# A change to a kernel

A Trainium2 kernel in raw Bass. Each change is traced through the code before it is run; then its result is given, and at the end why.

## The inputs

The reference program's inputs, by name, type and shape:

~~~text
x: float32 [128, 128, 256]
adj: int32 [128, 128, 128]
L0_gnn_ln1_g: float32 [256]
L0_gnn_ln1_b: float32 [256]
L0_gnn_ln2_g: float32 [256]
L0_gnn_ln2_b: float32 [256]
L0_gnn_wq: float32 [256, 256]
L0_gnn_bq: float32 [256]
L0_gnn_wk: float32 [256, 256]
L0_gnn_bk: float32 [256]
L0_gnn_wv: float32 [256, 256]
L0_gnn_bv: float32 [256]
L0_gnn_wo: float32 [256, 256]
L0_gnn_bo: float32 [256]
L0_gnn_w1: float32 [256, 1024]
L0_gnn_b1: float32 [1024]
L0_gnn_w2: float32 [1024, 256]
L0_gnn_b2: float32 [256]
L1_gnn_Wq: float32 [2, 128, 256]
L1_gnn_bq: float32 [2, 128]
L1_gnn_Wk: float32 [2, 128, 256]
L1_gnn_bk: float32 [2, 128]
L1_gnn_Wc: float32 [2, 256, 256]
L1_gnn_ln_g: float32 [2, 256]
L1_gnn_ln_b: float32 [2, 256]
~~~

## The kernel

This version passes the check below. Parts that the changes do not touch are left out, as marked.

~~~python
import math
from contextlib import ExitStack
import concourse.bass as bass
from concourse import mybir
F32, F16, BF16, I32 = mybir.dt.float32, mybir.dt.float16, mybir.dt.bfloat16, mybir.dt.int32
ALU, ACT, AX = mybir.AluOpType, mybir.ActivationFunctionType, mybir.AxisListType
P = 128
D = 256
KC = D // P
H, HD = 8, 32
FF = 4 * D
FC = FF // P
B = 4
R = B * P
# ... lines 15 to 19 left out
RING = 3
W_SCALE = 256.0
QK_SCALE = W_SCALE * W_SCALE
# ... lines 23 to 32 stand in the diff
          "C1.k-4", "Q.v1+0", "C1.ex-4", "C1.xW-4", "M.mT-1", "C1.PT-4", "A.exp0+0", "M.up0-1",
          "Q.v0+0", "M.up1-1", "A.PT0+0", "N.xT+1", "M.up2-1"]
VECTOR = ["A.PT1-1", "C0.S-3", "C0.max-3", "Q.q0+0", "A.S3-1", "A.max3-1", "A.AV0-1", "M.lo6-2",
          "Q.q1+0", "A.PT2-1", "A.AV1-1", "Q.k1+0", "A.AV2-1", "A.PT3-1", "C1.xT-4", "A.AV3-1",
          "Q.mA+0", "A.oT-1", "C0.PV-3", "M.x2-2", "A.wo-1", "A.st-1", "A.S0+0", "C1.S-4",
          "C1.max-4", "A.xh-1", "A.max0+0", "N.st+1", "Q.v1+0", "M.mT-1", "A.S1+0", "N.xh+1",
          "C1.PV-4", "M.lo0-1", "A.max1+0", "Q.v0+0", "M.mC-2", "N.xT+1", "A.PT0+0", "M.lo2-1",
          "C1.st-4", "C0.xT-2", "A.S2+0", "C0.st-3", "C1.xh-4", "M.lo4-1", "Q.k0+1", "C0.xh-3",
# ... lines 41 to 47 stand in the diff
    NG = x.shape[0] // B
    x_dram = x.rearrange("(g t b) p d -> g t p b d", t=2, b=B)
    adj_dram = adj.rearrange("(g t b) p k -> g t p b k", t=2, b=B)
    out_dram = out.rearrange("(g t b) p d -> g t p b d", t=2, b=B)
    with ExitStack() as ctx:
        def sb(name, shape, dt=F32):
            return ctx.enter_context(nc.sbuf_tensor(name, shape, dt))
        def sem(name):
            return ctx.enter_context(nc.semaphore(name))
        ident = sb("ident", [P, P])
        wqk_h, wqk_l = sb("wqk_h", [P, KC, 2 * D], F16), sb("wqk_l", [P, KC, 2 * D], F16)
        wv_h, wv_l = sb("wv_h", [P, KC, D], F16), sb("wv_l", [P, KC, D], F16)
        wo_h, wo_l = sb("wo_h", [P, KC, D], F16), sb("wo_l", [P, KC, D], F16)
        w1_h, w1_l = sb("w1_h", [P, KC, FF], F16), sb("w1_l", [P, KC, FF], F16)
        w2_h, w2_l = sb("w2_h", [P, FC, D], F16), sb("w2_l", [P, FC, D], F16)
        cqk_h, cqk_l = sb("cqk_h", [P, L, KC, 2 * P], F16), sb("cqk_l", [P, L, KC, 2 * P], F16)
        cw_h, cw_l = sb("cw_h", [P, L, KC, D], F16), sb("cw_l", [P, L, KC, D], F16)
# ... lines 65 to 67 left out
        b1_col = sb("b1_col", [P, FC])
# ... lines 69 to 78 left out
        xhat = area[:, 2048:3072].rearrange("p (b d) -> p b d", b=B)
        o_rows = xhat
        x1 = area[:, 3072:4096].rearrange("p (b d) -> p b d", b=B)
        x2 = area[:, 4096:5120].rearrange("p (b d) -> p b d", b=B)
        xhatN = area[:, 5120:6144].rearrange("p (b d) -> p b d", b=B)
# ... lines 84 to 86 left out
        raw_w1 = area[:, 2048:4096].rearrange("p (c n) -> p c n", c=KC)
        raw_w2 = area[:, 4096:6144].rearrange("p (c n) -> p c n", c=FC)
        raw_cqk = area[:, 6144:7168].rearrange("p (l w n) -> p l w n", l=L, w=2)
# ... lines 90 to 95 stand in the diff
        v_h, v_l = sb("v_h", [P, B, H, VW], F16), sb("v_l", [P, B, H, VW], F16)
        rot_h, rot_l = sb("rot_h", [P, KC, R], F16), sb("rot_l", [P, KC, R], F16)
        hid_h, hid_l = sb("hid_h", [P, RING, R], F16), sb("hid_l", [P, RING, R], F16)
        cT_h, cT_l = sb("cT_h", [P, KC, R], F16), sb("cT_l", [P, KC, R], F16)
        cq, ck = sb("cq", [P, R]), sb("ck", [P, R])
        cs = sb("cs", [P, L, B, P])
        xh3, x3 = sb("xh3", [P, B, D]), sb("x3", [P, B, D])
        bv_rep = xh3[:, 0, :].rearrange("p (c n) -> p c n", c=KC)
        cb_rep = xh3[:, 1, :].rearrange("p (c n) -> p c n", c=KC)
# ... lines 105 to 115 left out
        ps = ctx.enter_context(nc.psum_tensor("ps", [P, 8, 512], F32))
        psA = ps[:, 0:2, :]
        psUp = ps[:, 3, :]
        psQ = (ps[:, 2, :], ps[:, 3, :])
        psM = ps[:, 4:6, :]
        psC = ps[:, 6:8, :]
        psA_rows = psA.rearrange("p c (b d) -> p (c b) d", d=D)
        psM_rows = psM.rearrange("p c (b d) -> p (c b) d", d=D)
        psC_rows = psC.rearrange("p c (b d) -> p (c b) d", d=D)
        psA_heads = psA.rearrange("p c (h k) -> p (c h) k", k=P)
# ... lines 126 to 128 left out
        ld_raw = [sem(f"ld_raw{n}") for n in range(4)]
        ld_ln, ld_vec = sem("ld_ln"), sem("ld_vec")
        const_ok = sem("const_ok")
        prep_pe = sem("prep_pe")
        prep_act = sem("prep_act")
        prep_dve = sem("prep_dve")
        ld_x = [sem(f"ld_x{n}") for n in range(2)]
        ld_adjA, ld_adjC = sem("ld_adjA"), sem("ld_adjC")
        st_out = sem("st_out")
        stk = sem("stk")
        STK = 12 * 16
# ... lines 140 to 151 stand in the diff
        a_gelu, a_hi = sem("a_gelu"), sem("a_hi")
        a_cT, a_cq, a_ck, a_cW = (each_layer("a_" + n) for n in ("cT", "cq", "ck", "cW"))
        a_cexp, a_cPT = each_layer("a_cexp"), each_layer("a_cPT")
        d_xT = sem("d_xT")
        d_mt, d_mA, d_mC = sem("d_mt"), sem("d_mA"), sem("d_mC")
        d_S, d_max, d_nb = sem("d_S"), sem("d_max"), sem("d_nb")
        d_PT, d_rec, d_o, d_oT, d_x1 = (sem("d_" + n) for n in ("PT", "rec", "o", "oT", "x1"))
        d_mT, d_lo, d_x2 = (sem("d_" + n) for n in ("mT", "lo", "x2"))
        d_cT, d_cS, d_cmax, d_cnb = (each_layer("d_" + n) for n in ("cT", "cS", "cmax", "cnb"))
        d_crec, d_csc, d_cy = (each_layer("d_" + n) for n in ("crec", "csc", "cy"))
        d_st, d_mv, d_xh = ([sem(f"{n}{k}") for k in range(4)] for n in ("d_st", "d_mv", "d_xh"))
        p_ve, p_rs = ([sem(f"{n}{k}") for k in range(4)] for n in ("p_ve", "p_rs"))
        p_xb, p_x1b, p_cW, p_lo = sem("p_xb"), sem("p_x1b"), sem("p_cW"), sem("p_lo")
        p_cg, p_c = each_layer("p_cg"), each_layer("p_c")
        def need(eng, signal, g, per, k):
            pair, odd = g
            if isinstance(pair, int):
                count = min((2 * pair + odd) * per + k, NG * per)
                if count > 0:
                    eng.wait_ge(signal, count)
            else:
                eng.wait_ge(signal, pair * (2 * per) + (odd * per + k))
        def apart(eng):
            eng.sem_inc(waited, 1)
        def need_apart(eng, signal, g, per, k):
            need(eng, signal, g, per, k)
            apart(eng)
        def mm3(pe, dst, lh, ll, rh, rl, start, stop, **kw):
            pe.matmul(dst, lh, rh, start=start, stop=False, **kw)
            pe.matmul(dst, lh, rl, start=False, stop=False, **kw)
            return pe.matmul(dst, ll, rh, start=False, stop=stop, **kw)
        def split_hidden(eng, g, c, done):
# ... lines 184 to 189 stand in the diff
                ahead = int(entry[at:])
                par = (odd + ahead) % 2
                pair = it + (odd + ahead - par) // 2
                if not isinstance(it, int) or 0 <= 2 * pair + par < NG:
                    yield (*entry[:at].split("."), (pair, par))
        def run(eng, order, iteration):
            aheads = [int(entry[-2:]) for entry in order]
            start, stop = (4 - min(aheads)) // 2, (NG - max(aheads)) // 2
# ... lines 198 to 202 left out
            for n in range(2 * stop, NG - min(aheads)):
# ... lines 204 to 234 left out
        def _(sp):
            for n, v in enumerate((ln1_g, ln1_b, ln2_g, ln2_b)):
                sp.dma_start(ln_col[:, n, :], v.rearrange("(c p) -> p c", p=P),
                             allow_slow_non_contiguous=True).then_inc(ld_ln, 16)
            def rows(dram, g):
                return dram[bass.ds(g[0], 1), g[1]].rearrange("o p b d -> p (o b) d")
            def weights():
                for n, w in enumerate((wq, wk, wv, wo)):
                    sp.dma_start(raw_qkvo[:, n], w.rearrange("(c p) n -> p c n", p=P)).then_inc(ld_raw[0], 16)
                sp.dma_start(raw_w1, w1.rearrange("(c p) n -> p c n", p=P)).then_inc(ld_raw[1], 16)
                for l in range(L):
                    sp.dma_start(raw_cqk[:, l, 0], cWq[l]).then_inc(ld_raw[3], 16)
# ... lines 247 to 255 stand in the diff
                        need_apart(sp, t_S, g, B, 0)
                        for i in range(4):
                            need_apart(sp, a_qk[i], g, 1, 1)
                            need_apart(sp, d_qk[i], g, 1, 1)
                        for slot, parts in enumerate((slice(0, 3, 2), slice(0, 4, 3), slice(1, 3, 1))):
                            for j in range(4):
                                sp.dma_start(qkS[32 * slot:32 * slot + 32, :, j],
                                             qk16[32 * j:32 * j + 32, parts]).then_inc(stk, 16)
                    elif what == "ldA":
                        need_apart(sp, d_mC, g, 1, -2)
                        need_apart(sp, d_mA, g, 1, 0)
                        sp.dma_start(adj_in[:, :, :], rows(adj_dram, g)).then_inc(ld_adjA, 16)
                    elif what == "ldC":
                        need_apart(sp, d_mA, g, 1, 3)
                        need_apart(sp, d_mC, g, 1, 0)
                        sp.dma_start(adj_in[:, :, :], rows(adj_dram, g)).then_inc(ld_adjC, 16)
                    elif what == "sto":
                        need_apart(sp, p_c[1], g, 1, 1)
                        sp.dma_start(rows(out_dram, g), x3[:, :, :]).then_inc(st_out, 16)
            weights()
            run(sp, SYNC, iteration)
            sp.wait_ge(st_out, 16 * NG)
        @block.gpsimd
        def _(pool):
            pool.memset(ident[:, :], 0.0).then_inc(const_ok, 1)
# ... lines 281 to 312 left out
            def affine(g, l, dst, src):
                need(pool, d_xh[2 + l], g, 1, 1)
                pool.tensor_tensor(dst, src, over_graphs(cg_row[:, l, :]), ALU.mult).then_inc(p_cg[l], 1)
                need(pool, p_cg[l], g, 1, 1)
                pool.tensor_tensor(dst, dst, over_graphs(cb_row[:, l, :]), ALU.add).then_inc(p_c[l], 1)
# ... lines 318 to 343 left out
        def _(act):
# ... lines 345 to 356 left out
            act.wait_ge(prep_dve, PREP_DVE)
            act.wait_ge(const_ok, 6)
            def iteration(it, odd):
# ... lines 360 to 369 stand in the diff
                        need(act, stk, g, STK, 0)
                        act.activation(qk16[:, 2 * (i // 2), i % 2, :], psQ[i % 2], ACT.Identity,
                                       bias=bqk_col[:, i:i + 1]).then_inc(a_qk[i], 1)
                    elif stage == "Q":
                        need(act, t_v[b], g, 1, 1)
                        need(act, t_AV, g, B, 0)
                        act.copy(v_h[:, 2 * b:2 * b + 2, :, 0:HD].rearrange("p b h d -> p (b h) d"),
# ... lines 377 to 382 left out
                        last.then_inc(a_exp, 1)
                    elif what[:2] == "PT" and stage == "A":
                        need(act, t_PT, g, B, b + 1)
# ... lines 386 to 397 stand in the diff
                        need(act, (d_lo, p_lo)[b % 2], g, FC // 2, b // 2)
                        act.activation(hidden[:, b % 2, :], psUp, ACT.Gelu,
                                       bias=b1_col[:, b:b + 1], scale=1.0 / W_SCALE).then_inc(a_gelu, 1)
                        need(act, a_gelu, g, FC, b + 1)
                        act.copy(hid_h[:, b % RING, :], hidden[:, b % 2, :]).then_inc(a_hi, 1)
# ... lines 403 to 411 stand in the diff
                            need(act, t_cS[1 - l], g, 1, -1 if l == 0 else 2)
                            act.activation((cq, ck)[i][:, :], psC[:, i, :], ACT.Identity,
                                           bias=cb_col[:, i, l:l + 1],
                                           scale=1.0 / W_SCALE).then_inc((a_cq, a_ck)[i][l], 1)
# ... lines 416 to 422 left out
                        elif what == "xW":
                            need(act, t_cW[l], g, 1, 1)
                            need(act, t_cPV[1 - l], g, 1, -1 if l == 0 else 2)
                            act.activation(cW, psC_rows, ACT.Copy, scale=1.0 / W_SCALE).then_inc(a_cW[l], 1)
                        elif what == "PT":
                            need(act, t_cPT[l], g, 1, 1)
                            act.copy(cs[:, l], psC_PT[l]).then_inc(a_cPT[l], 1)
            run(act, SCALAR, iteration)
        @block.vector
        def _(dve):
# ... lines 433 to 456 left out
            def norm(g, n, dst, src):
# ... lines 458 to 462 left out
                last.then_inc(d_xh[n], 1)
# ... lines 464 to 498 left out
            def iteration(it, odd):
                for stage, what, g in steps(VECTOR, it, odd):
                    b = int(what[-1]) if what[-1].isdigit() else None
                    if what == "mA":
                        need(dve, ld_adjA, g, 16, 16)
                        need(dve, d_S, g, B, 0)
# ... lines 505 to 513 left out
                    elif what == "mC":
                        need(dve, ld_adjC, g, 16, 16)
                        need(dve, d_cS[1], g, 1, -1)
                        dve.tensor_scalar(biasC[:, g[1]], adj_in[:, :, :], 0, MASKED, ALU.is_equal, ALU.mult)\
                           .then_inc(d_mC, 1)
                    elif stage == "N" and what == "st":
# ... lines 520 to 530 stand in the diff
                        need(dve, a_qk[i], g, 1, 1)
                        dve.scalar_tensor_tensor(qk16[:, 2 * (i // 2) + 1, i % 2, :], psQ[i % 2],
                                                 bqk_col[:, i:i + 1], qk16[:, 2 * (i // 2), i % 2, :],
                                                 ALU.add, ALU.subtract).then_inc(d_qk[i], 1)
                    elif stage == "Q":
                        need(dve, a_v[b], g, 1, 1)
                        dve.tensor_tensor(
# ... lines 538 to 540 left out
                            ALU.subtract).then_inc(d_v[b], 1)
                    elif stage == "A" and what[:1] == "S":
                        need(dve, t_S, g, B, b + 1)
                        need(dve, d_mA, g, 1, 1)
                        need(dve, t_PT, g, B, b - 1)
                        dve.tensor_tensor(sc[:, b % 2], psA_heads,
                                          biasA[:, b].unsqueeze(1).broadcast_to([P, H, P]),
                                          ALU.add).then_inc(d_S, 1)
                    elif stage == "A" and what[:3] == "max":
                        need(dve, d_S, g, B, b + 1)
# ... lines 551 to 554 left out
                    elif stage == "A" and what[:2] == "PT":
                        need(dve, a_PT, g, B, b + 1)
                        dve.tensor_tensor(pT16[:, b % 2, 1], psA_heads, pT16[:, b % 2, 0], ALU.subtract)\
                           .then_inc(d_PT, 1)
                    elif what[:2] == "AV":
                        need(dve, t_AV, g, B, b + 1)
# ... lines 561 to 574 stand in the diff
                        need(dve, p_xb, g, 1, 1)
                        need(dve, d_x2, g, 1, 0)
                        dve.scalar_tensor_tensor(x1, psA_rows, 1.0 / W_SCALE, xin[:, g[1]],
                                                 ALU.mult, ALU.add).then_inc(d_x1, 1)
                    elif stage == "A" and what == "st":
# ... lines 580 to 589 stand in the diff
                    elif what == "x2":
                        need(dve, t_down, g, FC, FC)
                        need(dve, p_x1b, g, 1, 1)
                        need(dve, d_cy[0], g, 1, 0)
                        dve.scalar_tensor_tensor(x2, psM_rows, 1.0 / W_SCALE, x1,
                                                 ALU.mult, ALU.add).then_inc(d_x2, 1)
                    else:
                        l = int(stage[1])
# ... lines 598 to 605 stand in the diff
                            need(dve, t_cPV[l], g, 1, 0)
                            dve.tensor_tensor(cs[:, l], psC_S, biasC[:, g[1]], ALU.add).then_inc(d_cS[l], 1)
                        elif what == "max":
                            need(dve, d_cS[l], g, 1, 1)
# ... lines 610 to 612 left out
                        elif what == "PV":
# ... lines 614 to 616 left out
                            dve.scalar_tensor_tensor(cscale[:, l], cmax[:, l], -MASKED / 10, crec[:, l],
                                                     ALU.is_lt, ALU.mult).then_inc(d_csc[l], 1)
                            need(dve, d_csc[l], g, 1, 1)
# ... lines 620 to 626 stand in the diff
                                                                cscale[:, l, b:b + 1], residual[:, b],
                                                                ALU.mult, ALU.add)
                            last.then_inc(d_cy[l], 1)
                        elif what == "st":
                            need(dve, d_cy[l], g, 1, 1)
# ... lines 632 to 636 left out
        def _(pe):
# ... lines 638 to 646 left out
            for t in range(FC):
# ... lines 648 to 652 left out
            for l in range(L):
                for w in range(2):
                    for c in range(KC):
                        pe.transpose(ps[:, 3 + l, (w * KC + c) * P:(w * KC + c + 1) * P],
                                     raw_cqk[:, l, w, c * P:(c + 1) * P], ident[:, :])
                for c in range(KC):
                    for e in range(KC):
                        last = pe.transpose(ps[:, 5 + l, c * D + e * P:c * D + (e + 1) * P],
                                            raw_cw[:, l, e, c * P:(c + 1) * P], ident[:, :])
# ... lines 662 to 672 left out
            for c in range(KC):
                last = pe.matmul(ps[:, 7, 0:D], cb_rep[:, c], cwT[:, c],
# ... lines 675 to 686 stand in the diff
                               start=(c == 0), stop=(c == KC - 1))
                return last
            def to_rows(dst, x_h, x_l, w_h, w_l, b):
                for c in range(KC):
# ... lines 691 to 886 stand in the diff
                    elif stage == "A" and what[:1] == "S":
                        need(pe, stk, g, STK, STK)
# ... lines 889 to 892 left out
                        last.then_inc(t_S, 1)
                    elif stage == "A" and what[:2] == "PT":
                        need(pe, a_exp, g, B, b + 1)
                        for h in range(H):
                            last = pe.transpose(psA_heads[:, h], sc[:, b % 2, h], ident[:, :])
                        last.then_inc(t_PT, 1)
                    elif what[:2] == "AV":
                        need(pe, d_PT, g, B, b + 1)
                        if b == 0:
                            for made in d_v:
                                need(pe, made, g, 1, 1)
                        for h in range(H):
                            last = mm3(pe, psAV[:, h, 0:HD + 1], pT16[:, b % 2, 0, h], pT16[:, b % 2, 1, h],
# ... lines 906 to 924 stand in the diff
                        need(pe, (d_lo, p_lo)[c % 2], g, FC // 2, c // 2 + 1)
                        for b in range(B):
                            last = mm3(pe, psM_rows[:, b], hid_h[:, c % RING, b * P:(b + 1) * P],
                                       hid_l[:, c % RING, b * P:(b + 1) * P], w2_h[:, c, :], w2_l[:, c, :],
                                       start=(c == 0 and b % 2 == 0), stop=(c == FC - 1),
                                       skip_group_check=True)
# ... lines 931 to 945 stand in the diff
                            need(pe, a_cq[l], g, 1, 1)
                            need(pe, a_ck[l], g, 1, 1)
                            for b in range(B):
                                last = pe.matmul(psC_S[:, b], cq[:, b * P:(b + 1) * P], ck[:, b * P:(b + 1) * P],
# ... lines 950 to 956 stand in the diff
                        elif what == "PT":
                            need(pe, a_cexp[l], g, 1, 1)
                            for b in range(B):
                                last = pe.transpose(psC_PT[l][:, b], cs[:, l, b], ident[:, :])
                            last.then_inc(t_cPT[l], 1)
                        elif what == "PV":
                            need(pe, a_cPT[l], g, 1, 1)
                            if l == 0:
                                need(pe, a_cW[0], g, 1, 1)
# ... lines 966 to 989 left out
~~~

## The check

Each version is built for the chip and then run in the instruction-level simulator with its race detector on. The run must end, and the outputs must be finite and agree with the reference within bounds. A version can fail by a data race, a semaphore race, a deadlock, NaN or inf, wrong values, a read of memory that it has not written, or a refusal by the build. The simulator fills memory that was never written with NaN and refuses most reads of bytes that still belong to an earlier tile.

## Change 1, to the kernel above

~~~diff
--- before.py
+++ after.py
@@ -23,10 +23,9 @@
 TENSOR = ["Q.k0+0", "M.down2-2", "A.S2-1", "M.up4-2", "C0.q-3", "A.PT1-1", "M.down3-2", "M.up5-2",
           "C0.k-3", "Q.q0+0", "M.up6-2", "C0.S-3", "M.down4-2", "A.S3-1", "C0.xW-3", "Q.q1+0",
           "A.AV0-1", "A.PT2-1", "M.down5-2", "A.AV1-1", "Q.k1+0", "C0.PT-3", "A.PT3-1", "A.AV2-1",
-          "C1.xT-4", "M.up7-2", "A.AV3-1", "M.down6-2", "A.oT-1", "C0.PV-3", "M.down7-2", "A.wo-1",
-          "C1.q-4", "C1.k-4", "A.S0+0", "C1.S-4", "Q.v1+0", "C1.xW-4", "M.mT-1", "A.S1+0",
-          "C1.PT-4", "Q.v0+0", "M.up0-1", "C1.PV-4", "A.PT0+0", "M.up1-1", "N.xT+1", "M.down0-1",
-          "M.up2-1", "M.down1-1", "C0.xT-2", "M.up3-1"]
+          "M.up7-2", "A.AV3-1", "M.down6-2", "C0.PV-3", "M.down7-2", "A.wo-1", "C1.q-4", "C1.k-4",
+          "A.S0+0", "C1.S-4", "Q.v1+0", "C1.xW-4", "A.S1+0", "C1.PT-4", "Q.v0+0", "M.up0-1",
+          "C1.PV-4", "A.PT0+0", "M.up1-1", "M.down0-1", "M.up2-1", "M.down1-1", "M.up3-1"]
 SCALAR = ["C0.xT-3", "M.up3-2", "A.exp1-1", "M.up4-2", "C0.q-3", "Q.k0+0", "M.up5-2", "C0.k-3",
           "A.PT1-1", "Q.q0+0", "M.up6-2", "A.exp2-1", "C0.ex-3", "Q.q1+0", "C0.xW-3", "A.PT2-1",
           "A.exp3-1", "Q.k1+0", "C0.PT-3", "A.PT3-1", "C1.xT-4", "M.up7-2", "A.oT-1", "C1.q-4",
@@ -41,7 +40,8 @@
           "A.max2+0"]
 GPSIMD = ["M.lo1-1", "M.lo3-1", "N.xb+1", "C1.rs-4", "C0.rs-3", "M.lo5-1", "C1.af-4", "A.x1b-1",
           "C0.af-3", "M.lo7-1", "A.rs+0", "C1.cWb-3", "N.rs+2"]
-SYNC = ["Q.ldA+0", "Q.stk+0", "N.ld+1", "M.ldC-2", "C1.sto-4"]
+SYNC = ["Q.stk+0", "C1.xT-4", "A.oT-1", "N.ld+1", "M.ldC-2", "M.mT-1", "N.xT+1", "C0.xT-2",
+        "C1.sto-4", "Q.ldA+1"]
 QK = ("q0", "q1", "k0", "k1")
 def graph_blocks(nc, x, adj, ln1_g, ln1_b, ln2_g, ln2_b, wq, bq, wk, bk, wv, bv, wo, bo, w1, b1,
                  w2, b2, cWq, cbq, cbk, cWk, cWc, c_g, c_b, out):
@@ -90,6 +90,9 @@
         raw_cw = area[:, 7168:8192].rearrange("p (l c n) -> p l c n", l=L, c=KC)
         xin = sb("xin", [P, 2, B, D])
         xT_h, xT_l = sb("xT_h", [P, KC, R], F16), sb("xT_l", [P, KC, R], F16)
+        sN_h, sN_l = sb("sN_h", [P, KC, B, P], F16), sb("sN_l", [P, KC, B, P], F16)
+        sA_h, sA_l = sb("sA_h", [P, KC, B, P], F16), sb("sA_l", [P, KC, B, P], F16)
+        sC_h, sC_l = sb("sC_h", [P, KC, B, P], F16), sb("sC_l", [P, KC, B, P], F16)
         qk16 = sb("qk16", [P, 4, 2, R], F16)
         pT16 = sb("pT16", [P, 2, 2, H, P], F16)
         qkS = sb("qkS", [P, 2, 4, 2, R], F16)
@@ -140,12 +143,14 @@
         waited = sem("waited")
         def each_layer(name):
             return [sem(f"{name}{l}") for l in range(L)]
-        t_xT, t_S = sem("t_xT"), sem("t_S")
+        t_S = sem("t_S")
         t_qk, a_qk, d_qk = ([sem(f"{e}_qk{i}") for i in range(4)] for e in "tad")
         t_v, a_v, d_v = ([sem(f"{e}_v{i}") for i in range(2)] for e in "tad")
-        t_PT, t_AV, t_oT, t_wo = sem("t_PT"), sem("t_AV"), sem("t_oT"), sem("t_wo")
-        t_mT, t_up, t_down = sem("t_mT"), sem("t_up"), sem("t_down")
-        t_cT, t_cq, t_ck = each_layer("t_cT"), each_layer("t_cq"), each_layer("t_ck")
+        t_PT, t_AV, t_wo = sem("t_PT"), sem("t_AV"), sem("t_wo")
+        t_up, t_down = sem("t_up"), sem("t_down")
+        t_cq, t_ck = each_layer("t_cq"), each_layer("t_ck")
+        m_xT, m_oT, m_mT, m_cT = sem("m_xT"), sem("m_oT"), sem("m_mT"), each_layer("m_cT")
+        TURN = 2 * 16
         t_cS, t_cW, t_cPT, t_cPV = (each_layer("t_" + n) for n in ("cS", "cW", "cPT", "cPV"))
         a_xT, a_exp = sem("a_xT"), sem("a_exp")
         a_PT, a_oT, a_mT = sem("a_PT"), sem("a_oT"), sem("a_mT")
@@ -184,6 +189,8 @@
             need(eng, a_hi, g, FC, c + 1)
             eng.tensor_tensor(hid_l[:, c % RING, :], hidden[:, c % 2, :],
                               hid_h[:, c % RING, :], ALU.subtract).then_inc(done, 1)
+        def by_chunk(rows):
+            return rows.rearrange("p b (c d) -> p c b d", c=KC)
         def steps(order, it, odd):
             for entry in order:
                 at = max(entry.rfind("+"), entry.rfind("-"))
@@ -247,9 +254,30 @@
                     sp.dma_start(raw_cqk[:, l, 1], cWk[l]).then_inc(ld_raw[3], 16)
                     sp.dma_start(raw_cw[:, l], cWc[l].rearrange("(c p) n -> p c n", p=P)).then_inc(ld_raw[3], 16)
                 sp.dma_start(raw_w2, w2.rearrange("(c p) n -> p c n", p=P)).then_inc(ld_raw[2], 16)
+            def turn(g, dst_h, dst_l, src_h, src_l, a_made, d_made, m_done):
+                need_apart(sp, a_made, g, 1, 1)
+                sp.dma_start_transpose(dst_h.rearrange("p c (b t) -> p (c b) t", t=P),
+                                       src_h.rearrange("p c b d -> p (c b d)")).then_inc(m_done, 16)
+                need_apart(sp, d_made, g, 1, 1)
+                sp.dma_start_transpose(dst_l.rearrange("p c (b t) -> p (c b) t", t=P),
+                                       src_l.rearrange("p c b d -> p (c b d)")).then_inc(m_done, 16)
             def iteration(it, odd):
                 for stage, what, g in steps(SYNC, it, odd):
-                    if stage == "N":
+                    if what == "xT" and stage == "N":
+                        for used in (*t_qk, *t_v):
+                            need_apart(sp, used, g, 1, 0)
+                        turn(g, xT_h, xT_l, sN_h, sN_l, a_xT, d_xT, m_xT)
+                    elif what == "oT":
+                        need_apart(sp, t_up, g, FC, 0)
+                        turn(g, rot_h, rot_l, sA_h, sA_l, a_oT, d_oT, m_oT)
+                    elif what == "mT":
+                        need_apart(sp, t_wo, g, 1, 1)
+                        turn(g, rot_h, rot_l, sA_h, sA_l, a_mT, d_mT, m_mT)
+                    elif what == "xT":
+                        l = int(stage[1])
+                        need_apart(sp, t_cW[1 - l], g, 1, -1 if l == 0 else 2)
+                        turn(g, cT_h, cT_l, sC_h, sC_l, a_cT[l], d_cT[l], m_cT[l])
+                    elif stage == "N":
                         need_apart(sp, d_x1, g, 1, -1)
                         sp.dma_start(xin[:, g[1]], rows(x_dram, g)).then_inc(ld_x[g[1]], 16)
                     elif what == "stk":
@@ -360,10 +388,9 @@
                 for stage, what, g in steps(SCALAR, it, odd):
                     b = int(what[-1]) if what[-1].isdigit() else None
                     if stage == "N":
-                        need(act, t_xT, g, 1, 1)
-                        for used in (*t_qk, *t_v):
-                            need(act, used, g, 1, 0)
-                        act.copy(xT_h[:, :, :], psC).then_inc(a_xT, 1)
+                        need(act, d_xh[0], g, 1, 1)
+                        need(act, m_xT, g, TURN, 0)
+                        act.copy(sN_h[:, :, :, :], by_chunk(xhatN)).then_inc(a_xT, 1)
                     elif what in QK:
                         i = QK.index(what)
                         need(act, t_qk[i], g, 1, 1)
@@ -386,12 +413,13 @@
                         need(act, t_AV, g, B, b - 1)
                         act.copy(pT16[:, b % 2, 0], psA_heads).then_inc(a_PT, 1)
                     elif what == "oT":
-                        need(act, t_oT, g, 1, 1)
-                        need(act, t_up, g, FC, 0)
-                        act.copy(rot_h[:, :, :], psA).then_inc(a_oT, 1)
+                        need(act, d_o, g, B, B)
+                        need(act, m_mT, g, TURN, 0)
+                        act.copy(sA_h[:, :, :, :], by_chunk(o_rows)).then_inc(a_oT, 1)
                     elif what == "mT":
-                        need(act, t_mT, g, 1, 1)
-                        act.copy(rot_h[:, :, :], psM).then_inc(a_mT, 1)
+                        need(act, d_xh[1], g, 1, 1)
+                        need(act, m_oT, g, TURN, TURN)
+                        act.copy(sA_h[:, :, :, :], by_chunk(xhat)).then_inc(a_mT, 1)
                     elif what[:2] == "up":
                         need(act, t_up, g, FC, b + 1)
                         need(act, t_down, g, FC, b + 1 - RING)
@@ -403,9 +431,13 @@
                     else:
                         l = int(stage[1])
                         if what == "xT":
-                            need(act, t_cT[l], g, 1, 1)
-                            need(act, t_cW[1 - l], g, 1, -1 if l == 0 else 2)
-                            act.copy(cT_h[:, :, :], psC).then_inc(a_cT[l], 1)
+                            if l == 0:
+                                need(act, d_x2, g, 1, 1)
+                                need(act, m_cT[1], g, TURN, -TURN)
+                            else:
+                                need(act, d_xh[2], g, 1, 1)
+                                need(act, m_cT[0], g, TURN, 2 * TURN)
+                            act.copy(sC_h[:, :, :, :], by_chunk((x2, xh3[:, :, :])[l])).then_inc(a_cT[l], 1)
                         elif what in ("q", "k"):
                             i = "qk".index(what)
                             need(act, (t_cq, t_ck)[i][l], g, 1, 1)
@@ -520,11 +552,13 @@
                         need(dve, ld_x[g[1]], (g[0], 0), 8, 16)
                         stats(g, 0, xin[:, g[1]])
                     elif stage == "N" and what == "xh":
-                        need(dve, t_xT, g, 1, 0)
+                        need(dve, a_xT, g, 1, 0)
+                        need(dve, d_xT, g, 1, 0)
                         norm(g, 0, xhatN, xin[:, g[1]])
                     elif stage == "N":
                         need(dve, a_xT, g, 1, 1)
-                        dve.tensor_tensor(xT_l[:, :, :], psC, xT_h[:, :, :], ALU.subtract)\
+                        need(dve, m_xT, g, TURN, 0)
+                        dve.tensor_tensor(sN_l[:, :, :, :], by_chunk(xhatN), sN_h[:, :, :, :], ALU.subtract)\
                            .then_inc(d_xT, 1)
                     elif what in QK:
                         i = QK.index(what)
@@ -561,14 +595,16 @@
                         dve.reciprocal(rec[:, b, :], psAV[:, :, HD]).then_inc(d_rec, 1)
                         need(dve, d_rec, g, B, b + 1)
                         if b == 0:
-                            need(dve, t_mT, g, 1, 0)
+                            need(dve, a_mT, g, 1, 0)
+                            need(dve, d_mT, g, 1, 0)
                         dve.tensor_tensor(o_rows[:, b].rearrange("p (h d) -> p h d", h=H),
                                           psAV[:, :, 0:HD],
                                           rec[:, b, :].unsqueeze(2).broadcast_to([P, H, HD]),
                                           ALU.mult).then_inc(d_o, 1)
                     elif what == "oT":
                         need(dve, a_oT, g, 1, 1)
-                        dve.tensor_tensor(rot_l[:, :, :], psA, rot_h[:, :, :], ALU.subtract)\
+                        need(dve, m_mT, g, TURN, 0)
+                        dve.tensor_tensor(sA_l[:, :, :, :], by_chunk(o_rows), sA_h[:, :, :, :], ALU.subtract)\
                            .then_inc(d_oT, 1)
                     elif what == "wo":
                         need(dve, t_wo, g, 1, 1)
@@ -580,10 +616,12 @@
                         need(dve, d_x1, g, 1, 1)
                         stats(g, 1, x1)
                     elif stage == "A" and what == "xh":
+                        need(dve, d_oT, g, 1, 1)
                         norm(g, 1, xhat, x1)
                     elif what == "mT":
                         need(dve, a_mT, g, 1, 1)
-                        dve.tensor_tensor(rot_l[:, :, :], psM, rot_h[:, :, :], ALU.subtract)\
+                        need(dve, m_oT, g, TURN, TURN)
+                        dve.tensor_tensor(sA_l[:, :, :, :], by_chunk(xhat), sA_h[:, :, :, :], ALU.subtract)\
                            .then_inc(d_mT, 1)
                     elif what[:2] == "lo":
                         split_hidden(dve, g, b, d_lo)
@@ -598,8 +636,12 @@
                         rows3 = (xh3, x3)[l]
                         if what == "xT":
                             need(dve, a_cT[l], g, 1, 1)
-                            dve.tensor_tensor(cT_l[:, :, :], psC, cT_h[:, :, :], ALU.subtract)\
-                               .then_inc(d_cT[l], 1)
+                            if l == 0:
+                                need(dve, m_cT[1], g, TURN, -TURN)
+                            else:
+                                need(dve, m_cT[0], g, TURN, 2 * TURN)
+                            dve.tensor_tensor(sC_l[:, :, :, :], by_chunk((x2, xh3[:, :, :])[l]), sC_h[:, :, :, :],
+                                              ALU.subtract).then_inc(d_cT[l], 1)
                         elif what == "S":
                             need(dve, t_cS[l], g, 1, 1)
                             need(dve, d_mC, g, 1, 1)
@@ -620,7 +662,8 @@
                             need(dve, t_cPV[l], g, 1, 1)
                             need(dve, p_c[0], g, 1, l)
                             if l == 0:
-                                need(dve, t_cT[1], g, 1, 0)
+                                need(dve, a_cT[1], g, 1, 0)
+                                need(dve, d_cT[1], g, 1, 0)
                             residual = (x2, x3)[l]
                             for b in range(B):
                                 last = dve.scalar_tensor_tensor(rows3[:, b], psC_rows[:, b],
@@ -675,12 +718,6 @@
                                  start=(c == 0), stop=(c == KC - 1))
             last.then_inc(prep_pe, 1)
             pe.wait_ge(prep_dve, PREP_DVE)
-            def transposes(dst, rows, signal):
-                for c in range(KC):
-                    for b in range(B):
-                        last = pe.transpose(dst[:, c, b * P:(b + 1) * P], rows[:, b, c * P:(c + 1) * P],
-                                            ident[:, :])
-                last.then_inc(signal, 1)
             def to_columns(dst, w_h, w_l, x_h, x_l, n):
                 for c in range(KC):
                     last = mm3(pe, dst, w_h[:, c, n:n + P], w_l[:, c, n:n + P], x_h[:, c, :], x_l[:, c, :],
@@ -691,196 +728,110 @@
                     last = mm3(pe, dst, x_h[:, c, b * P:(b + 1) * P], x_l[:, c, b * P:(b + 1) * P],
                                w_h[:, c, :], w_l[:, c, :], start=(c == 0), stop=(c == KC - 1))
                 return last
+            def freed(g, *before):
+                pair, odd = g
+                for signal, behind, per, k in before:
+                    if not isinstance(pair, int):
+                        pe.wait_ge(signal, pair * (2 * per) + ((odd - behind) * per + k))
+                        return
+                    group = 2 * pair + odd - behind
+                    if 0 <= group < NG:
+                        pe.wait_ge(signal, group * per + k)
+                        return
             def iteration(it, odd):
                 for stage, what, g in steps(TENSOR, it, odd):
                     b = int(what[-1]) if what[-1].isdigit() else None
                     step = stage + "." + what
                     if step == "Q.k0":
-                        need(pe, d_v[0], g, 1, 0)
-                        if isinstance(it, int):
-                            need(pe, d_o, g, B, -4)
+                        freed(g, (d_v[0], 1, 1, 1))
                     elif step == "A.S2":
-                        need(pe, d_PT, g, B, 1)
+                        freed(g, (d_PT, 0, 4, 1))
                     elif step == "M.up4":
-                        need(pe, a_gelu, g, FC, 4)
-                        if isinstance(it, int):
-                            need(pe, d_v[1], g, 1, 2)
+                        freed(g, (a_gelu, 0, 8, 4))
                     elif step == "C0.q":
-                        need(pe, d_cT[0], g, 1, 1)
-                        if isinstance(it, int):
-                            need(pe, d_xT, g, 1, 4)
-                            need(pe, d_cy[1], g, 1, -1)
+                        freed(g, (d_cy[1], 2, 1, 1), (d_cy[0], 1, 1, 1))
                     elif step == "A.PT1":
-                        need(pe, d_S, g, B, 3)
+                        freed(g, (d_S, 0, 4, 3))
                     elif step == "M.up5":
-                        need(pe, a_gelu, g, FC, 5)
-                        if isinstance(it, int):
-                            need(pe, d_v[1], g, 1, 2)
+                        freed(g, (a_gelu, 0, 8, 5))
                     elif step == "C0.k":
-                        need(pe, d_cT[0], g, 1, 1)
-                        if isinstance(it, int):
-                            need(pe, d_xT, g, 1, 4)
-                            need(pe, d_cy[1], g, 1, -1)
+                        freed(g, (d_cy[1], 2, 1, 1), (d_cy[0], 1, 1, 1))
                     elif step == "Q.q0":
-                        need(pe, d_qk[2], g, 1, 1)
-                        if isinstance(it, int):
-                            need(pe, d_o, g, B, -4)
+                        freed(g, (d_qk[2], 0, 1, 1))
                     elif step == "M.up6":
-                        need(pe, a_gelu, g, FC, 6)
-                        if isinstance(it, int):
-                            need(pe, d_v[1], g, 1, 2)
+                        freed(g, (a_gelu, 0, 8, 6))
                     elif step == "C0.S":
-                        need(pe, a_cq[0], g, 1, 1)
-                        if isinstance(it, int):
-                            need(pe, d_xT, g, 1, 4)
-                            need(pe, d_cy[1], g, 1, -1)
+                        freed(g, (a_cq[0], 0, 1, 1))
                     elif step == "A.S3":
-                        need(pe, d_PT, g, B, 2)
+                        freed(g, (d_PT, 0, 4, 2))
                     elif step == "C0.xW":
-                        need(pe, d_cS[0], g, 1, 1)
-                        need(pe, a_ck[0], g, 1, 1)
-                        if isinstance(it, int):
-                            need(pe, d_xT, g, 1, 4)
-                            need(pe, d_cy[1], g, 1, -1)
+                        freed(g, (d_cS[0], 0, 1, 1))
+                        freed(g, (a_ck[0], 0, 1, 1))
                     elif step == "Q.q1":
-                        need(pe, a_gelu, g, FC, -9)
-                        if isinstance(it, int):
-                            need(pe, d_v[1], g, 1, 0)
+                        freed(g, (a_gelu, 2, 8, 7), (d_v[1], 1, 1, 1))
                     elif step == "A.AV0":
-                        need(pe, d_qk[0], g, 1, 2)
-                        if isinstance(it, int):
-                            need(pe, d_o, g, B, 0)
+                        freed(g, (d_qk[0], -1, 1, 1), (d_v[0], 0, 1, 1))
                     elif step == "A.PT2":
-                        need(pe, d_S, g, B, 4)
+                        freed(g, (d_S, 0, 4, 4))
                     elif step == "A.AV1":
-                        need(pe, d_o, g, B, 1)
-                        if isinstance(it, int):
-                            need(pe, d_qk[0], g, 1, 2)
+                        freed(g, (d_o, 0, 4, 1))
                     elif step == "Q.k1":
-                        need(pe, d_qk[1], g, 1, 1)
-                        if isinstance(it, int):
-                            need(pe, a_gelu, g, FC, -9)
+                        freed(g, (d_qk[1], 0, 1, 1))
                     elif step == "C0.PT":
-                        need(pe, a_cW[0], g, 1, 1)
-                        if isinstance(it, int):
-                            need(pe, d_xT, g, 1, 4)
-                            need(pe, d_cy[1], g, 1, -1)
+                        freed(g, (a_cW[0], 0, 1, 1))
                     elif step == "A.PT3":
-                        need(pe, d_PT, g, B, 3)
+                        freed(g, (d_PT, 0, 4, 3))
                     elif step == "A.AV2":
-                        need(pe, d_o, g, B, 2)
-                        if isinstance(it, int):
-                            need(pe, d_qk[0], g, 1, 2)
-                    elif step == "C1.xT":
-                        need(pe, a_cPT[0], g, 1, 2)
-                        need(pe, a_cW[0], g, 1, 2)
-                        if isinstance(it, int):
-                            need(pe, d_xT, g, 1, 5)
-                            need(pe, d_cy[1], g, 1, 0)
+                        freed(g, (d_o, 0, 4, 2))
                     elif step == "M.up7":
-                        need(pe, d_qk[3], g, 1, 3)
-                        if isinstance(it, int):
-                            need(pe, a_gelu, g, FC, 7)
+                        freed(g, (d_qk[3], -2, 1, 1), (a_gelu, 0, 8, 7))
                     elif step == "A.AV3":
-                        need(pe, d_o, g, B, 3)
-                        if isinstance(it, int):
-                            need(pe, d_qk[0], g, 1, 2)
-                    elif step == "A.oT":
-                        need(pe, d_PT, g, B, 4)
+                        freed(g, (d_o, 0, 4, 3))
                     elif step == "C0.PV":
-                        need(pe, d_cT[1], g, 1, 0)
-                        if isinstance(it, int):
-                            need(pe, a_cPT[0], g, 1, 1)
-                            need(pe, d_xT, g, 1, 4)
-                            need(pe, a_cW[0], g, 1, 1)
+                        freed(g, (a_cPT[0], 0, 1, 1))
+                        freed(g, (a_cW[0], 0, 1, 1))
                     elif step == "A.wo":
-                        need(pe, d_oT, g, 1, 1)
+                        freed(g, (d_PT, 0, 4, 4))
                     elif step == "C1.q":
-                        need(pe, d_cy[0], g, 1, 2)
-                        if isinstance(it, int):
-                            need(pe, d_cT[1], g, 1, 1)
-                            need(pe, d_xT, g, 1, 5)
+                        freed(g, (d_cy[0], -1, 1, 1), (d_cy[1], 1, 1, 1))
                     elif step == "C1.k":
-                        need(pe, d_cy[0], g, 1, 2)
-                        if isinstance(it, int):
-                            need(pe, d_cT[1], g, 1, 1)
-                            need(pe, d_xT, g, 1, 5)
+                        freed(g, (d_cy[0], -1, 1, 1), (d_cy[1], 1, 1, 1))
                     elif step == "A.S0":
-                        need(pe, d_x1, g, 1, 0)
+                        freed(g, (d_x1, 1, 1, 1))
                     elif step == "C1.S":
-                        need(pe, a_cq[1], g, 1, 1)
-                        if isinstance(it, int):
-                            need(pe, d_cy[0], g, 1, 2)
-                            need(pe, d_xT, g, 1, 5)
+                        freed(g, (a_cq[1], 0, 1, 1))
                     elif step == "Q.v1":
-                        need(pe, a_gelu, g, FC, -8)
-                        if isinstance(it, int):
-                            need(pe, d_qk[3], g, 1, 1)
+                        freed(g, (a_gelu, 2, 8, 8), (d_qk[3], 0, 1, 1))
                     elif step == "C1.xW":
-                        need(pe, d_cS[1], g, 1, 1)
-                        need(pe, a_ck[1], g, 1, 1)
-                        if isinstance(it, int):
-                            need(pe, d_cy[0], g, 1, 2)
-                            need(pe, d_xT, g, 1, 5)
-                    elif step == "M.mT":
-                        need(pe, d_x2, g, 1, 0)
+                        freed(g, (d_cS[1], 0, 1, 1))
+                        freed(g, (a_ck[1], 0, 1, 1))
                     elif step == "A.S1":
-                        need(pe, d_S, g, B, 1)
+                        freed(g, (d_S, 0, 4, 1))
                     elif step == "C1.PT":
-                        need(pe, a_cW[1], g, 1, 1)
-                        if isinstance(it, int):
-                            need(pe, d_cy[0], g, 1, 2)
-                            need(pe, d_xT, g, 1, 5)
+                        freed(g, (a_cW[1], 0, 1, 1))
                     elif step == "Q.v0":
-                        need(pe, d_o, g, B, 0)
-                        if isinstance(it, int):
-                            need(pe, d_qk[0], g, 1, 1)
+                        freed(g, (d_o, 1, 4, 4), (d_qk[0], 0, 1, 1))
                     elif step == "M.up0":
-                        need(pe, d_v[1], g, 1, 2)
-                        if isinstance(it, int):
-                            need(pe, a_gelu, g, FC, 0)
+                        freed(g, (d_v[1], -1, 1, 1), (a_gelu, 1, 8, 8))
                     elif step == "C1.PV":
-                        need(pe, a_cW[1], g, 1, 1)
-                        need(pe, a_cPT[1], g, 1, 1)
-                        if isinstance(it, int):
-                            need(pe, d_cy[0], g, 1, 2)
-                            need(pe, d_xT, g, 1, 5)
+                        freed(g, (a_cW[1], 0, 1, 1))
+                        freed(g, (a_cPT[1], 0, 1, 1))
                     elif step == "A.PT0":
-                        need(pe, d_S, g, B, 2)
+                        freed(g, (d_S, 0, 4, 2))
                     elif step == "M.up1":
-                        need(pe, a_gelu, g, FC, 1)
-                        if isinstance(it, int):
-                            need(pe, d_v[1], g, 1, 2)
-                    elif step == "N.xT":
-                        need(pe, d_cy[1], g, 1, -4)
-                        if isinstance(it, int):
-                            need(pe, d_cy[0], g, 1, -3)
-                            need(pe, d_xT, g, 1, 0)
+                        freed(g, (a_gelu, 0, 8, 1))
                     elif step == "M.down0":
-                        need(pe, d_mT, g, 1, 1)
+                        freed(g, (d_x2, 1, 1, 1))
                     elif step == "M.up2":
-                        need(pe, a_gelu, g, FC, 2)
-                        if isinstance(it, int):
-                            need(pe, d_v[1], g, 1, 2)
-                    elif step == "C0.xT":
-                        need(pe, d_xT, g, 1, 4)
-                        if isinstance(it, int):
-                            need(pe, d_cy[1], g, 1, -1)
-                            need(pe, d_cy[0], g, 1, 0)
+                        freed(g, (a_gelu, 0, 8, 2))
                     elif step == "M.up3":
-                        need(pe, a_gelu, g, FC, 3)
-                        if isinstance(it, int):
-                            need(pe, d_v[1], g, 1, 2)
-                    if stage == "N":
-                        need(pe, d_xh[0], g, 1, 1)
-                        transposes(psC, xhatN, t_xT)
-                    elif what in QK:
+                        freed(g, (a_gelu, 0, 8, 3))
+                    if what in QK:
                         i = QK.index(what)
-                        need(pe, a_xT, g, 1, 1)
-                        need(pe, d_xT, g, 1, 1)
+                        need(pe, m_xT, g, TURN, TURN)
                         to_columns(psQ[i % 2], wqk_h, wqk_l, xT_h, xT_l, i * P).then_inc(t_qk[i], 1)
                     elif stage == "Q":
-                        need(pe, d_xT, g, 1, 1)
+                        need(pe, m_xT, g, TURN, TURN)
                         for n in range(2):
                             last = to_rows(psQ[b][:, n * D:(n + 1) * D], xT_h, xT_l, wv_h, wv_l, 2 * b + n)
                         last.then_inc(t_v[b], 1)
@@ -906,19 +857,13 @@
                                        v_h[:, b, h, 0:HD + 1], v_l[:, b, h, 0:HD + 1],
                                        start=True, stop=True)
                         last.then_inc(t_AV, 1)
-                    elif what == "oT":
-                        need(pe, d_o, g, B, B)
-                        transposes(psA, o_rows, t_oT)
                     elif what == "wo":
-                        need(pe, d_oT, g, 1, 1)
+                        need(pe, m_oT, g, TURN, TURN)
                         for b in range(B):
                             last = to_rows(psA_rows[:, b], rot_h, rot_l, wo_h, wo_l, b)
                         last.then_inc(t_wo, 1)
-                    elif what == "mT":
-                        need(pe, d_xh[1], g, 1, 1)
-                        transposes(psM, xhat, t_mT)
                     elif what[:2] == "up":
-                        need(pe, d_mT, g, 1, 1)
+                        need(pe, m_mT, g, TURN, TURN)
                         to_columns(psUp, w1_h, w1_l, rot_h, rot_l, b * P).then_inc(t_up, 1)
                     elif what[:4] == "down":
                         c = b
@@ -931,15 +876,9 @@
                         last.then_inc(t_down, 1)
                     else:
                         l = int(stage[1])
-                        if what == "xT":
-                            if l == 0:
-                                need(pe, d_x2, g, 1, 1)
-                            else:
-                                need(pe, d_xh[2], g, 1, 1)
-                            transposes(psC, (x2, xh3)[l], t_cT[l])
-                        elif what in ("q", "k"):
+                        if what in ("q", "k"):
                             i = "qk".index(what)
-                            need(pe, d_cT[l], g, 1, 1)
+                            need(pe, m_cT[l], g, TURN, TURN)
                             to_columns(psC[:, i, :], cqk_h[:, l], cqk_l[:, l], cT_h, cT_l, i * P)\
                                 .then_inc((t_cq, t_ck)[i][l], 1)
                         elif what == "S":
@@ -950,7 +889,7 @@
                                                  start=True, stop=True)
                             last.then_inc(t_cS[l], 1)
                         elif what == "xW":
-                            need(pe, d_cT[l], g, 1, 1)
+                            need(pe, m_cT[l], g, TURN, TURN)
                             for b in range(B):
                                 last = to_rows(psC_rows[:, b], cT_h, cT_l, cw_h[:, l], cw_l[:, l], b)
                             last.then_inc(t_cW[l], 1)
~~~

### Trace

Step 1. Hunks in order.
- TENSOR loses C1.xT, A.oT, M.mT, N.xT and C0.xT.
- SYNC gains those five, and ldA moves from +0 to +1.
- New F16 staging pairs sN, sA and sC, each [P, 2, 4, 128].
- t_xT, t_oT, t_mT, t_cT go; m_xT, m_oT, m_mT, m_cT and TURN=32 come.
- `by_chunk` is new.
- SP gets `turn`, two transposing DMAs per turn.
- ACT and DVE split the fp32 rows into staging instead of splitting PSUM.
- DVE gets new waits before xhatN, o_rows, xhat and xh3 writes.
- PE's bank guards become `freed`, and its operand waits become m_*.

Step 2. Space and count. The new buffers take 6 × 2 × 512 × 2 = 12288 bytes per partition. The printed buffers come to about 143 KiB, so the growth is small against 208 KiB; the unseen buffers are not totalled. Five semaphores leave and five arrive (m_cT is two).

Step 3. Is the transpose legal? Source and destination are F16 in SBUF, with 128 partitions and 1024 columns viewed as eight 128-column blocks. The Trainium skill's DMA page requires HWDGE, a 2-byte dtype, a partition count that is a multiple of 16 and an SBUF destination. SP is HWDGE and all of these hold. All transposes issue from SP, so there is one transposing stream and the cross-stream corruption rule is not met. The source order is (c, b, d) and the destination is [d, (c b), t]; block c·4+b lands at columns b·128..b·128+127 of chunk c, which is what `x_h[:, c, b * P:(b + 1) * P]` reads. The split into h and l is elementwise, so it survives the move unchanged.

Step 4. Does m_xT mix increments? Group g gives 16 for h and 16 for l. PE waits g·32+32, so only both complete transfers satisfy it. The next h is issued after a_xT(g+1), and ACT first waits `need(act, m_xT, g, TURN, 0)`, so the previous turn has landed. DVE's wait at g·32 comes after a_xT(g), when that value has already been reached; h(g) in flight cannot be what satisfies it.

Step 5. sA and rot. oT(g): ACT waits m_mT at 32g, DVE the same. mT(g): both wait m_oT at 32g+32. The rot write for oT waits t_up at 8g, and for mT waits t_wo at g+1. The old readers of rot have therefore finished. For rows, o_rows waits a_mT and d_mT at g; xhat waits d_oT at g+1, which follows a_oT. All reads of the shared area are covered.

Step 6. sC for the first trips. C0.xT(1) has m_cT[1] count 32−32 = 0, so no wait is emitted. Could ACT overwrite sC_h while the DMA of group 0 reads it? SCALAR runs C0.xT(0) at step 3, then C0.q(0) in the same step, which needs t_cq[0]=1, issued after PE's m_cT[0] ≥ 32; C0.xT(1) comes at step 4. DVE does C0.S(0) at step 3 before C0.xT(1). Ordered on both engines. The cT write for group 1 likewise emits no t_cW[1] wait, but it waits a_cT[0]=2, which follows ACT's C0.xW(0) and hence t_cW[0]=1.

Step 7. sC in a middle trip, n=10. C1.xT(6) waits m_cT[0] at 6·32+64 = 256, groups 0..7; C0.xT(7) was issued at step 9. C0.xT(8) waits m_cT[1] at 224, groups 0..6, issued earlier in step 10. For cT, C1.xT(6) waits t_cW[0] ≥ 8 (groups 0..7), and C0.xT(8) waits t_cW[1] ≥ 7 (groups 0..6). Each wait is met by an earlier position.

Step 8. xh3 and x2. C0.PV(7) rewrites xh3 after a_cT[1] ≥ 7 and d_cT[1] ≥ 7, so C1.xT(6) has been read. x2 waits d_cy[0] ≥ g; d_cy[0] descends from PE work behind m_cT[0], itself behind both staging reads. Closed by that chain.

Step 9. Does SP deadlock? At step n the order is stk(n), C1.xT(n−4), oT(n−1), ld(n+1), ldC(n−2), mT(n−1), xT(n+1), C0.xT(n−2), sto(n−4), ldA(n+1).
- stk(n) needs k1(n); PE's entries before it use m_xT(n), m_mT(n−2), m_cT[0](n−3) and stk(n−1), all issued in step n−1.
- C1.xT needs C0.xW(n−3), before k1 on PE; oT needs up7(n−2) and the AVs, before wo.
- ld(n+1) needs x1(n−1), after wo, whose m_oT was issued just before.
- ldC needs mA(n), fed by ldA(n) at the end of step n−1.
- mT is waited by up0(n−1), after v0 on PE; xT needs v0(n) and v1(n).
- C0.xT(n−2) needs ACT's step n+1 first entry, whose x2(n−2) finishes in step n.
- sto(n−4) waits for the pool's C1.af, behind lo5(n−1), that is up5 at PE's step n+1. PE reaches it with m_cT[0](n−2), m_xT(n+1) and stk(n) already issued, and mA(n+1) is later in VECTOR.
The cycle stays open.

Step 10. adj_in. ldA(n+1) waits d_mC ≥ n−1 and d_mA ≥ n+1, so mC(n−2) and mA(n) have read it. ldC(n−2) waits d_mA ≥ n+1. At n=1 the d_mC count is 0 and no mC is due. At n=NG, min caps d_mA at NG. Alternation holds.

Step 11. `freed`, bank by bank.
- Banks 0–1 run S0, S1, PT0, S2, PT1, S3, PT2, PT3, wo; the guards are d_x1, d_S 1, d_S 2, d_PT 1, d_S 3, d_PT 2, d_S 4, d_PT 3, d_PT 4, each the previous reader.
- Bank 2 runs k0, q0, v0, with AV's d_o guards around v0; AV0 falls back to d_v[0] when group n does not exist. psAV's definition is left out; the guards fit bank 2.
- Bank 3: up4..6(n−2), q1, k1, up7, v1, up0..3(n−1). q1 takes a_gelu 7 of n−2, else d_v[1] of n−1; up0 takes d_v[1] of n, else a_gelu 8 of n−2. Both ends fit.
- Banks 4–5 hold only downs now; down0 waits d_x2 of the previous group.
- Banks 6–7: C0.q waits d_cy[1] of n−5, else d_cy[0] of n−4; C1.q waits d_cy[0] of n−3, else d_cy[1] of n−5.

Step 12. Loop bounds. TENSOR's largest ahead falls to 0, so its steady loop may run to NG−1. There, behind −1 on n−4 and −2 on n−2 reach at most group n, which exists; at n=8 the furthest back is n−5=3. The prologue lines are left out.

Step 13. Weighing. No fault was found. The riskiest new access is ACT's overwrite of sC_h for group 1, closed by C0.q(0) standing before it in SCALAR and by `need(pe, m_cT[l], g, TURN, TURN)`. Residual doubt lies in the transpose builder's view rules and the unseen `run` lines. The forecast is a pass.

Verdict before the run: it passes the check (chance of passing: 77 in 100).

### Result

The version passed the check.

## Why change 1 passed

A near version deadlocked:

~~~text
DeadlockException: Deadlock detected!
simulate(): machine quiescent with 52 timeline(s) still parked — deadlock:
  core 0 I-1337: parked on SemWait { wait: SyncWait { sync_type: semaphore, id: 211, ant_name: Some("d_mv1"), wait_mode: sem_ge_imm, wait_value: Some(1), wait_reg: None }, receive_overhead_ns: 35 }
  core 0 I-139: parked on SemWait { wait: SyncWait { sync_type: semaphore, id: 187, ant_name: Some("d_oT"), wait_mode: sem_ge_imm, wait_value: Some(1), wait_reg: None }, receive_overhead_ns: 0 }
[cut]
~~~

From that version to this one:

~~~diff
--- before.py
+++ after.py
@@ -41,6 +41,6 @@
 GPSIMD = ["M.lo1-1", "M.lo3-1", "N.xb+1", "C1.rs-4", "C0.rs-3", "M.lo5-1", "C1.af-4", "A.x1b-1",
           "C0.af-3", "M.lo7-1", "A.rs+0", "C1.cWb-3", "N.rs+2"]
-SYNC = ["C1.xT-4", "A.oT-1", "Q.ldA+0", "Q.stk+0", "N.ld+1", "M.mT-1", "M.ldC-2", "N.xT+1",
-        "C0.xT-2", "C1.sto-4"]
+SYNC = ["Q.stk+0", "C1.xT-4", "A.oT-1", "N.ld+1", "M.ldC-2", "M.mT-1", "N.xT+1", "C0.xT-2",
+        "C1.sto-4", "Q.ldA+1"]
 QK = ("q0", "q1", "k0", "k1")
 def graph_blocks(nc, x, adj, ln1_g, ln1_b, ln2_g, ln2_b, wq, bq, wk, bk, wv, bv, wo, bo, w1, b1,
~~~

It could most easily have broken in SP's in-order queue. `VECTOR` prints `"Q.mA+0", "A.oT-1"`: DVE makes mA(n) before it makes the low half of oT(n−1). mA(n) waits `need(dve, ld_adjA, g, 16, 16)`. SP's turn for oT(n−1) waits `need_apart(sp, d_made, g, 1, 1)`, here `d_oT`. So SP must issue ldA(n) before it blocks on oT(n−1).

The passing `SYNC` ends in `"Q.ldA+1"`, so ldA(n) goes out in step n−1. The near version had `"A.oT-1", "Q.ldA+0"`. At n=1 SP parks on `d_oT` ≥ 1 for group 0 with ldA(1) behind it, while DVE waits at mA(1) for `ld_adjA` ≥ 32, ahead of its oT(0). That is a cycle. The message's `d_oT` wait with value 1 (I-139) fits SP's wait. The `d_mv1` wait is likely downstream: layer-norm statistics of x1, which needs wo(0). Its issuing line is left out, and the other 50 parked entries are cut.

Before the change SP had no wait on `d_oT`, and `"Q.ldA+0"` stood first in `SYNC`, ahead of the step's other waits, so it was safe.

The deciding rule comes from the code: each engine passes its waits in program order, so a wait must not stand ahead of the instruction that leads to its increment. The message confirms the stall.

The trace in hindsight. The forecast was right. Step 9 decided it, with step 10 covering `adj_in` reuse. Step 9 reached only part of the cause: it records "fed by ldA(n) at the end of step n−1", but only for ldC. For oT it lists "up7(n−2) and the AVs" and leaves out `d_oT`, which stands behind mA(n) on DVE; that is the near version's cycle.

Steps 2, 11 and 12 rested partly on left-out lines: `area` and `VW`, `psAV`, and `run`. For this check the result settles the builder's acceptance of the transpose views, the space, and the prologue and tail. On a chip all of this is not run.

To carry over. When a blocking wait is added to an in-order DMA queue, list what the awaited engine must pass before it increments, and check that every load those entries need is issued ahead of the wait on that queue.
